# A change to a kernel

A Trainium2 kernel in Tile for eight cores. Each change is traced through the code before it is run; then its result is given, and at the end why.

## The reference

~~~python
import numpy as np
import jax
import jax.numpy as jnp
def _softmax(x, axis=-1):
    return jax.nn.softmax(x, axis=axis)
def _gelu(x):
    return jax.nn.gelu(x, approximate=True)
def _silu(x):
    return jax.nn.silu(x)
def _sigmoid(x):
    return jax.nn.sigmoid(x)
def _layernorm(x, axis=-1, eps=1e-05):
    m = jnp.mean(x, axis=axis, keepdims=True)
    v = jnp.var(x, axis=axis, keepdims=True)
    return (x - m) / jnp.sqrt(v + eps)
def _scatter_add(tgt, idx, src, axis=0):
    return tgt.at[idx].add(src)
def _segment_sum(src, seg, n):
    return jax.ops.segment_sum(src, seg, n)
kernel_name = 'mk_xattn_ffn_d1_seqx_r8_9951dc'
def setup_float32(seed: int=0):
    np.random.seed(seed)
    _w = jnp.asarray
    def _rec_inputs():
        import jax
        import jax.numpy as jnp
        _rk = jax.random.key(0)
        x = -0.000125 + 0.9999 * jax.random.normal(jax.random.fold_in(_rk, 1), (32, 64, 128), jnp.float32)
        _lenS = 64 - jax.random.randint(jax.random.fold_in(_rk, 7), (32,), 0, max(1, 64 // 4) + 1, jnp.int32)
        _lenS2 = 64 - jax.random.randint(jax.random.fold_in(_rk, 8), (32,), 0, max(1, 64 // 4) + 1, jnp.int32)
        _ctx_1024P = jax.random.normal(jax.random.fold_in(_rk, 11), (32, 16, 128), jnp.float32)
        _ctx_1024c = jax.random.dirichlet(jax.random.fold_in(_rk, 511), 0.3 * jnp.ones((16,), jnp.float32), (32, 64))
        _ctx_1024t = jnp.einsum('bsk,bkd->bsd', _ctx_1024c, _ctx_1024P)
        _ctx_1024t = _ctx_1024t * jax.lax.rsqrt(jnp.mean(jnp.square(_ctx_1024t)) + 1e-12) * 0.953939
        ctx_1024 = -1.52775e-05 + 0.999936 * (_ctx_1024t + 0.3 * jax.random.normal(jax.random.fold_in(_rk, 611), (32, 64, 128), jnp.float32))
        return (x, ctx_1024)
    x, ctx_1024 = _rec_inputs()
    def _L0_xattn_setup():
        import jax, jax.numpy as jnp
        import numpy as np
        D_MODEL = 128
        HEAD_SIZE = 128
        CONTEXT_SIZE = 128
        key = jax.random.key(0)
        kq, kk, kv, kwq, kwk, kwv = jax.random.split(key, 6)
        B, S = (32, 128)
        scale = 1.0 / np.sqrt(D_MODEL)
        return {'query': jax.random.normal(kq, (B, S, D_MODEL), dtype=jnp.float32), 'key': jax.random.normal(kk, (B, S, D_MODEL), dtype=jnp.float32), 'value': jax.random.normal(kv, (B, S, D_MODEL), dtype=jnp.float32), 'w_q': jax.random.normal(kwq, (D_MODEL, HEAD_SIZE), dtype=jnp.float32) * scale, 'w_k': jax.random.normal(kwk, (D_MODEL, HEAD_SIZE), dtype=jnp.float32) * scale, 'w_v': jax.random.normal(kwv, (D_MODEL, HEAD_SIZE), dtype=jnp.float32) * scale, 'mask': 1}
    _L0_xattn_all = _L0_xattn_setup()
    _L0_xattn_in = {k: v for k, v in _L0_xattn_all.items() if k in ('w_q', 'w_k', 'w_v')}
    del _L0_xattn_all
    def _L0_ffn_setup():
        import jax, jax.numpy as jnp
        import numpy as np
        D_MODEL = 128
        N_EXPERTS = 8
        TOP_K = 2
        HIDDEN = 4 * D_MODEL
        key = jax.random.key(0)
        ks = jax.random.split(key, 6)
        B, S = (2, 256)
        x = jax.random.normal(ks[0], (B, S, D_MODEL), dtype=jnp.float32)
        shared_w1 = jax.random.normal(ks[1], (HIDDEN, D_MODEL), dtype=jnp.float32) * 0.02
        shared_w2 = jax.random.normal(ks[2], (D_MODEL, HIDDEN), dtype=jnp.float32) * 0.02
        experts_w1 = jax.random.normal(ks[3], (N_EXPERTS, HIDDEN, D_MODEL), dtype=jnp.float32) * 0.02
        experts_w2 = jax.random.normal(ks[4], (N_EXPERTS, D_MODEL, HIDDEN), dtype=jnp.float32) * 0.02
        gate_w = jax.random.normal(ks[5], (N_EXPERTS, D_MODEL), dtype=jnp.float32) * 0.02
        return {'x': x, 'shared_w1': shared_w1, 'shared_w2': shared_w2, 'experts_w1': experts_w1, 'experts_w2': experts_w2, 'gate_w': gate_w}
    _L0_ffn_all = _L0_ffn_setup()
    _L0_ffn_in = {k: v for k, v in _L0_ffn_all.items() if k in ('shared_w1', 'shared_w2', 'experts_w1', 'experts_w2', 'gate_w')}
    del _L0_ffn_all
    return {'x': x, 'ctx_1024': ctx_1024, 'L0_xattn_w_q': _L0_xattn_in['w_q'], 'L0_xattn_w_k': _L0_xattn_in['w_k'], 'L0_xattn_w_v': _L0_xattn_in['w_v'], 'L0_ffn_shared_w1': _L0_ffn_in['shared_w1'], 'L0_ffn_shared_w2': _L0_ffn_in['shared_w2'], 'L0_ffn_experts_w1': _L0_ffn_in['experts_w1'], 'L0_ffn_experts_w2': _L0_ffn_in['experts_w2'], 'L0_ffn_gate_w': _L0_ffn_in['gate_w']}
def reference_float32(x, ctx_1024, L0_xattn_w_q, L0_xattn_w_k, L0_xattn_w_v, L0_ffn_shared_w1, L0_ffn_shared_w2, L0_ffn_experts_w1, L0_ffn_experts_w2, L0_ffn_gate_w):
    import jax
    import jax.numpy as jnp
    def _L0_xattn_ref(query, key, value, w_q, w_k, w_v, mask):
        import jax, jax.numpy as jnp
        import numpy as np
        D_MODEL = 128
        HEAD_SIZE = 128
        CONTEXT_SIZE = 128
        q = jnp.einsum('bsd,dh->bsh', query, w_q)
        k = jnp.einsum('bsd,dh->bsh', key, w_k)
        v = jnp.einsum('bsd,dh->bsh', value, w_v)
        scale = 1.0 / np.sqrt(query.shape[-1]).astype(np.float32)
        scores = jnp.einsum('bqh,bkh->bqk', q, k) * scale
        if mask:
            S = scores.shape[1]
            causal = jnp.tril(jnp.ones((S, S), dtype=bool))
            scores = jnp.where(causal, scores, -jnp.inf)
        attn = jax.nn.softmax(scores, axis=-1)
        out = jnp.einsum('bqk,bkh->bqh', attn, v)
        return out
    def _L0_ffn_ref(x, shared_w1, shared_w2, experts_w1, experts_w2, gate_w):
        import jax, jax.numpy as jnp
        import numpy as np
        D_MODEL = 128
        N_EXPERTS = 8
        TOP_K = 2
        HIDDEN = 4 * D_MODEL
        B, S, D = x.shape
        T = B * S
        x_flat = x.reshape(T, D)
        shared = jnp.einsum('td,dh->th', x_flat, shared_w1.T)
        shared = jnp.einsum('th,hd->td', jax.nn.silu(shared), shared_w2.T)
        gate_logits = x_flat @ gate_w.T
        top_k_gates, top_k_idx = jax.lax.top_k(gate_logits, TOP_K)
        top_k_gates = jax.nn.softmax(top_k_gates, axis=1)
        gates = jnp.zeros((T, N_EXPERTS), dtype=x.dtype)
        gates = gates.at[jnp.arange(T)[:, None], top_k_idx].set(top_k_gates)
        h = jnp.einsum('td,ehd->teh', x_flat, experts_w1)
        expert_out = jnp.einsum('teh,edh->ted', jax.nn.silu(h), experts_w2)
        selected = jnp.einsum('ted,te->td', expert_out, gates)
        return (shared + selected).reshape(B, S, D)
    x = x + _L0_xattn_ref(_layernorm(x, axis=-1), ctx_1024, ctx_1024, L0_xattn_w_q, L0_xattn_w_k, L0_xattn_w_v, 1)
    x = x + _L0_ffn_ref(_layernorm(x, axis=-1), L0_ffn_shared_w1, L0_ffn_shared_w2, L0_ffn_experts_w1, L0_ffn_experts_w2, L0_ffn_gate_w)
    return x
_drawn_inputs = setup_float32
def setup_float32(seed=0):
    import zlib
    import numpy as np
    out = dict(_drawn_inputs(seed))
    spreads = {}
    factors = {}
    for name, (base, spread) in spreads.items():
        noise = np.random.default_rng([zlib.crc32(name.encode()), seed]).standard_normal(out[name].shape)
        drawn = base * np.exp(spread * noise) if base else spread * noise
        out[name] = jnp.asarray(drawn.astype(out[name].dtype))
    for name, factor in factors.items():
        out[name] = (out[name] * factor).astype(out[name].dtype)
    return out
def setup_inputs():
    return {k: jnp.asarray(v).astype(jnp.bfloat16) for k, v in setup_float32(0).items()}
def reference(**inputs):
    out = reference_float32(**{k: v.astype(jnp.float32) for k, v in inputs.items()})
    return jax.tree.map(lambda v: v.astype(jnp.bfloat16), out)
~~~

## The kernel

This version passes the check below.

~~~python
import concourse.bass as bass
from concourse import mybir
from concourse.libnrt import CoreAddress, get_dma_mask_from_physical, logical_to_physical_core_id
BF = mybir.dt.bfloat16
F32 = mybir.dt.float32
U32 = mybir.dt.uint32
ALU = mybir.AluOpType
ACT = mybir.ActivationFunctionType
AX = mybir.AxisListType
ENG = mybir.EngineType
def input_shard_spec():
    eight = ("core_a", "core_b", "hbm")
    return {"x": (eight, None, None), "ctx_1024": (eight, None, None)}
def kernel(tc, ins, outs):
    nc = tc.nc
    P, D, T, E, H, HT = 128, 128, 2, 8, 512, 4
    out = outs[0]
    x_d = ins["x"][:, :, :].rearrange("b s d -> (b s) d").rearrange("(t p) d -> p t d", p=P)
    c_d = ins["ctx_1024"][:, :, :].rearrange("b s d -> (b s) d").rearrange("(t p) d -> p t d", p=P)
    with tc.sbuf_pool(name="sb", bufs=1) as sb, tc.sbuf_pool(name="work", bufs=3) as wk, \
            tc.manual_schedule(engines={ENG.PE, ENG.Activation, ENG.DVE, ENG.Pool, ENG.SP}):
        def t_(shape, dt, name):
            return sb.tile(shape, dt, name=name)
        fps_cm = tc.psum_pool(name="fps", bufs=1)
        fps = fps_cm.__enter__()
        def front(name, shape, dt=F32):
            return fps.tile(shape, dt, name=name, tag="f", bufs=7)
        X = t_([P, T, D], BF, "X")
        cT = t_([P, 1, T * P], BF, "cT")
        wq = t_([P, D], BF, "wq")
        wkk = t_([P, D], BF, "wkk")
        wv = t_([P, D], BF, "wv")
        gw = t_([E, D], BF, "gw")
        w1s = t_([P, 1, H], BF, "w1s")
        w2s = t_([P, HT, D], BF, "w2s")
        w1d = ins["L0_ffn_experts_w1"][:, :, :].rearrange("e h d -> (e h) d")
        w2d = ins["L0_ffn_experts_w2"][:, :, :].rearrange("e d h -> (e d) h")
        G = 4
        w1T = [t_([P, 1, G * H], BF, f"w1T{g}") for g in range(E // G)]
        w2T = [t_([P, HT, G * D], BF, f"w2T{g}") for g in range(E // G)]
        ident = t_([P, P], BF, "ident")
        cen = t_([P, P], BF, "cen")
        mask = t_([P, P], BF, "mask")
        iota = t_([P, E], F32, "iota")
        eps1 = t_([P, 1], F32, "eps1")
        junk = t_([P, 256], BF, "junk")
        NEG = -1e30
        nc.sync.dma_start(out=X[:], in_=x_d)
        nc.sync.dma_start(out=wq[:], in_=ins["L0_xattn_w_q"][:, :])
        nc.sync.dma_start_transpose(out=cT[:], in_=ins["ctx_1024"][:, :, :].rearrange("b s d -> (b s) d"))
        nc.gpsimd.dma_start(out=wkk[:], in_=ins["L0_xattn_w_k"][:, :])
        nc.scalar.preload_act_table_set("natural_log_exp_and_others")
        nc.sync.dma_start_transpose(out=w1s[:], in_=ins["L0_ffn_shared_w1"][:, :])
        nc.sync.dma_start_transpose(out=w1T[0][:], in_=w1d[0:G * H, :])
        nc.sync.dma_start_transpose(out=w2s[:], in_=ins["L0_ffn_shared_w2"][:, :])
        nc.sync.dma_start_transpose(out=w2T[0][:], in_=w2d[0:G * D, :])
        nc.sync.dma_start_transpose(out=w1T[1][:], in_=w1d[G * H:2 * G * H, :])
        nc.sync.dma_start_transpose(out=w2T[1][:], in_=w2d[G * D:2 * G * D, :])
        nc.vector.memset(junk[:], 0.0)
        nc.vector.memset(ident[:], 0.0)
        nc.vector.memset(eps1[:], 1e-5 * D)
        nc.vector.memset(mask[:], 0.0)
        nc.gpsimd.affine_select(out=ident[:], in_=ident[:], compare_op=ALU.not_equal, fill=1.0, base=0, pattern=[[-1, P]], channel_multiplier=1)
        nc.gpsimd.dma_start(out=wv[:], in_=ins["L0_xattn_w_v"][:, :])
        nc.gpsimd.affine_select(out=mask[:], in_=mask[:], compare_op=ALU.is_ge, fill=NEG, base=0, pattern=[[-1, P]], channel_multiplier=1)
        nc.gpsimd.memset(mask[64:128, 0:64], NEG)
        nc.gpsimd.dma_start(out=gw[:], in_=ins["L0_ffn_gate_w"][:, :])
        nc.gpsimd.iota(iota[:], pattern=[[1, E]], base=0, channel_multiplier=0, allow_small_or_imprecise_dtypes=True)
        nc.vector.tensor_scalar_add(cen[:], ident[:], -1.0 / D)
        xtp = front("xtp", [P, T, P], BF)
        dum = fps.tile([P, 512], F32, name="dum", tag="d", bufs=1)
        def spin(n, w=P):
            for _ in range(n):
                nc.tensor.matmul(dum[:, 0:w], lhsT=junk[:, 0:P], rhs=junk[:, 0:w], start=True, stop=True)
        def stats(st, mv, src):
            nc.vector.bn_stats(out=st, in_=src)
            nc.vector.bn_aggr(out=mv, in_=st)
        st1 = t_([P, T, 6], F32, "st1")
        mv1 = t_([P, T, 2], F32, "mv1")
        rs = t_([P, T], F32, "rs")
        lnv = t_([P, T], F32, "lnv")
        wqc = t_([P, P], BF, "wqc")
        xT = t_([P, T, P], BF, "xT")
        qT = t_([P, T, P], BF, "qT")
        kT = t_([P, T, P], BF, "kT")
        V = t_([P, T, P], BF, "V")
        spin(6, 256)
        wqcp = front("wqcp", [P, P])
        ktp = [front(f"ktp{t}", [P, P]) for t in range(T)]
        qtp = [front(f"qtp{t}", [P, P]) for t in range(T)]
        S0 = front("S0", [P, P])
        for t in range(T):
            nc.tensor.transpose(xtp[:, t, :], X[:, t, :], ident[:])
        nc.tensor.matmul(wqcp[:], lhsT=cen[:], rhs=wq[:], start=True, stop=True)
        nc.tensor.matmul(S0[:], lhsT=ident[:], rhs=mask[:], start=True, stop=False)
        for t in range(T):
            nc.vector.bn_stats(out=st1[:, t, :], in_=X[:, t, :])
        nc.vector.tensor_copy(xT[:, 0, :], xtp[:, 0, :])
        for t in range(T):
            nc.vector.bn_aggr(out=mv1[:, t, :], in_=st1[:, t, :])
        nc.scalar.copy(wqc[:], wqcp[:])
        nc.scalar.copy(xT[:, 1, :], xtp[:, 1, :])
        nc.scalar.activation(lnv[:], mv1[:, :, 1], ACT.Ln, bias=eps1[:], scale=float(D))
        S1 = front("S1", [P, P])
        S = [S0, S1]
        vp = front("vp", [P, T, P])
        nc.tensor.matmul(ktp[0][:], lhsT=wkk[:], rhs=cT[:, 0, 0:P], start=True, stop=True)
        nc.tensor.matmul(qtp[0][:], lhsT=wqc[:], rhs=xT[:, 0, :], start=True, stop=True)
        nc.tensor.matmul(ktp[1][:], lhsT=wkk[:], rhs=cT[:, 0, P:2 * P], start=True, stop=True)
        nc.tensor.matmul(qtp[1][:], lhsT=wqc[:], rhs=xT[:, 1, :], start=True, stop=True)
        for t in range(T):
            nc.vector.tensor_copy(kT[:, t, :], ktp[t][:])
            nc.scalar.copy(qT[:, t, :], qtp[t][:])
            if t == 0:
                nc.scalar.activation(rs[:], lnv[:], ACT.Exp, scale=-0.5)
        nrs = t_([P, T], F32, "nrs")
        nc.vector.tensor_scalar_mul(nrs[:], rs[:], -1.0)
        nc.tensor.matmul(S0[:], lhsT=qT[:, 0, :], rhs=kT[:, 0, :], start=False, stop=True)
        nc.tensor.matmul(S1[:], lhsT=ident[:], rhs=mask[:], start=True, stop=False)
        nc.tensor.matmul(S1[:], lhsT=qT[:, 1, :], rhs=kT[:, 1, :], start=False, stop=True)
        for t in range(T):
            nc.tensor.matmul(vp[:, t, :], lhsT=cT[:, 0, t * P:(t + 1) * P], rhs=wv[:], start=True, stop=True)
        spin(5)
        nmr = t_([P, T], F32, "nmr")
        pr = t_([P, T, P], BF, "pr")
        sm = t_([P, T], F32, "sm")
        low = t_([P, P], F32, "low")
        for t in range(T):
            nc.vector.tensor_scalar(low[:], S[t][:], nrs[:, t:t + 1], 3e38, ALU.mult, ALU.min, accum_out=nmr[:, t:t + 1])
        nc.scalar.activation(pr[:, 0, :], S[0][:], ACT.Exp, bias=nmr[:, 0:1], scale=rs[:, 0:1], accum_out=sm[:, 0:1])
        nc.scalar.copy(V[:], vp[:])
        nc.scalar.activation(pr[:, 1, :], S[1][:], ACT.Exp, bias=nmr[:, 1:2], scale=rs[:, 1:2], accum_out=sm[:, 1:2])
        ri = t_([P, T], F32, "ri")
        smb = t_([P, 1], BF, "smb")
        e2 = t_([P, 1], F32, "e2")
        dg = t_([P, P], BF, "dg")
        pT = t_([P, T, P], BF, "pT")
        x2 = t_([P, T, P], F32, "x2")
        st2 = t_([P, T, 6], F32, "st2")
        mv2 = t_([P, T, 2], F32, "mv2")
        r2 = t_([P, T], F32, "r2")
        xn = t_([P, T, P], BF, "xn")
        xnT = t_([P, T, P], BF, "xnT")
        ptp = [front(f"ptp{t}", [P, P], BF) for t in range(T)]
        op1 = front("op1", [P, P])
        gwp = front("gwp", [P, E], BF)
        z0 = front("z0", [P, P])
        gT = t_([P, E], BF, "gT")
        nc.tensor.transpose(ptp[0][:], pr[:, 0, :], ident[:])
        nc.vector.tensor_scalar_mul(dg[:], ident[:], sm[:, 0:1])
        nc.vector.tensor_copy(pT[:, 0, :], ptp[0][:])
        nc.tensor.transpose(gwp[:], gw[:], ident[0:E, 0:E])
        nc.scalar.copy(gT[:], gwp[:])
        spin(1)
        nc.tensor.matmul(z0[:], lhsT=dg[:], rhs=X[:, 0, :], start=True, stop=False)
        spin(1)
        nc.tensor.matmul(z0[:], lhsT=pT[:, 0, :], rhs=V[:, 0, :], start=False, stop=True)
        nc.tensor.transpose(ptp[1][:], pr[:, 1, :], ident[:])
        nc.scalar.copy(pT[:, 1, :], ptp[1][:])
        nc.vector.tensor_copy(smb[:], sm[:, 0:1])
        nc.vector.tensor_scalar(e2[:], smb[:], smb[:], 1e-5, ALU.mult, ALU.mult)
        nc.vector.reciprocal(ri[:, 0:1], smb[:])
        spin(5)
        nc.tensor.matmul(op1[:], lhsT=pT[:, 1, :], rhs=V[:, 1, :], start=True, stop=True)
        spin(7)
        fps_cm.__exit__(None, None, None)
        stats(st2[:, 0, :], mv2[:, 0, :], z0[:])
        nc.vector.reciprocal(ri[:, 1:2], sm[:, 1:2])
        nc.vector.tensor_scalar_mul(x2[:, 0, :], z0[:], ri[:, 0:1])
        nc.vector.scalar_tensor_tensor(x2[:, 1, :], op1[:], ri[:, 1:2], X[:, 1, :], ALU.mult, ALU.add)
        mhalf = t_([P, 1], F32, "mhalf")
        ve = t_([P, 1], F32, "ve")
        nc.gpsimd.memset(mhalf[:], -0.5)
        nc.scalar.activation(lnv[:, 0:1], mv2[:, 0, 1:2], ACT.Ln, bias=e2[:])
        nc.scalar.activation(r2[:, 0:1], lnv[:, 0:1], ACT.Exp, scale=-0.5)
        nc.scalar.preload_act_table_set("silu_and_others")
        nc.vector.tensor_scalar(xn[:, 0, :], z0[:], mv2[:, 0, 0:1], r2[:, 0:1], ALU.subtract, ALU.mult)
        nc.vector.bn_stats(out=st2[:, 1, :], in_=x2[:, 1, :])
        nc.vector.bn_aggr(out=mv2[:, 1, :], in_=st2[:, 1, :])
        nc.vector.tensor_scalar_add(ve[:], mv2[:, 1, 1:2], 1e-5)
        nc.gpsimd.tensor_tensor(r2[:, 1:2], ve[:], mhalf[:], op=ALU.pow)
        every = [t_([P // 2, 8, 2, D], BF, f"every{t}") for t in range(T)]
        with tc.psum_pool(name="ps", bufs=1) as ps:
            def big(name, shape, dt=F32):
                return ps.tile(shape, dt, name=name, tag="h", bufs=3)
            def small(name, shape, dt=F32):
                return ps.tile(shape, dt, name=name, tag="a", bufs=2)
            xnp0 = small("xnp0", [P, P], BF)
            nc.tensor.transpose(xnp0[:], xn[:, 0, :], ident[:])
            h_of = {i: big(f"h{i}", [P, 2, HT, P]) for i in range(2)}
            for k in range(HT):
                nc.tensor.matmul(h_of[1][:, 1, k, :], lhsT=junk[:, 0:P], rhs=junk[:, 0:P], start=True, stop=True)
            nc.vector.tensor_copy(xnT[:, 0, :], xnp0[:])
            nc.vector.tensor_scalar(xn[:, 1, :], x2[:, 1, :], mv2[:, 1, 0:1], r2[:, 1:2], ALU.subtract, ALU.mult)
            lgp = [None, None]
            def logits(t):
                lgp[t] = small(f"lgp{t}", [P, E])
                nc.tensor.matmul(lgp[t][:], lhsT=xnT[:, t, :], rhs=gT[:], start=True, stop=True)
            m8 = t_([P, T, 8], F32, "m8")
            i8 = t_([P, T, 8], U32, "i8")
            idf = t_([P, T, 2], F32, "idf")
            df = t_([P, T], F32, "df")
            th = t_([P, T], F32, "th")
            ga = t_([P, T, 2, E], F32, "ga")
            gs = t_([P, T, E], F32, "gs")
            gd = t_([P, T, E], F32, "gd")
            gates = t_([P, T, E], F32, "gates")
            lg = t_([P, T, E], F32, "lg")
            def route_lg(t):
                nc.vector.tensor_copy(lg[:, t, :], lgp[t][:])
            def route_a(t):
                nc.vector.tensor_tensor(df[:, t:t + 1], m8[:, t, 0:1], m8[:, t, 1:2], op=ALU.subtract)
                nc.vector.max_index(i8[:, t, :], m8[:, t, :], lg[:, t, :])
            def route_hot(t):
                eng = nc.vector if t == 0 else nc.gpsimd
                eng.tensor_copy(idf[:, t, :], i8[:, t, 0:2])
                for k in range(2):
                    eng.tensor_scalar(ga[:, t, k, :], iota[:], idf[:, t, k:k + 1], 0.5, ALU.is_equal, ALU.mult)
                eng.tensor_add(gs[:, t, :], ga[:, t, 0, :], ga[:, t, 1, :])
                eng.tensor_sub(gd[:, t, :], ga[:, t, 0, :], ga[:, t, 1, :])
            def route_act(t):
                nc.scalar.activation(th[:, t:t + 1], df[:, t:t + 1], ACT.Tanh, scale=0.5)
            def route_b(t):
                nc.vector.scalar_tensor_tensor(gates[:, t, :], gd[:, t, :], th[:, t:t + 1], gs[:, t, :], ALU.mult, ALU.add)
            groups = [[(0, -1)], [(0, 0), (0, 1)], [(0, 2), (0, 3)], [(1, -1), (1, 0)], [(1, 1), (1, 2)],
                      [(1, 3), (0, 4)], [(0, 5), (1, 5)], [(0, 6), (1, 4)], [(0, 7), (1, 6)], [(1, 7)]]
            acc = t_([P, T, D], F32, "acc")
            y = [t_([P, D], BF, f"y{t}") for t in range(T)]
            s_of, o_of = {}, {}
            n = len(groups)
            def up(i, only=None):
                if i not in h_of:
                    h_of[i] = big(f"h{i}", [P, 2, HT, P])
                h = h_of[i]
                for j, (t, e) in enumerate(groups[i]):
                    if only is not None and j != only:
                        continue
                    for k in range(HT):
                        if e < 0:
                            w = w1s[:, 0, k * P:(k + 1) * P]
                        else:
                            o = (e % G) * H + k * P
                            w = w1T[e // G][:, 0, o:o + P]
                        nc.tensor.matmul(h[:, j, k, :], lhsT=w, rhs=xnT[:, t, :], start=True, stop=True)
            def silu(i):
                m = len(groups[i])
                s = wk.tile([P, 2, HT, P], BF, name=f"s{i}", tag="s")
                nc.scalar.activation(s[:, 0:m], h_of[i][:, 0:m], ACT.Silu)
                s_of[i] = s
            def down(i):
                m = len(groups[i])
                if i == n - 2:
                    o = [big(f"o{i}a", [P, D])[:], small(f"o{i}b", [P, D])[:]]
                elif i == n - 1:
                    o = [big(f"o{i}", [P, D])[:]]
                else:
                    ot = small(f"o{i}", [P, 2, D])
                    o = [ot[:, j, :] for j in range(m)]
                for j, (t, e) in enumerate(groups[i]):
                    for k in range(HT):
                        if e < 0:
                            w = w2s[:, k, :]
                        else:
                            w = w2T[e // G][:, k, (e % G) * D:(e % G + 1) * D]
                        nc.tensor.matmul(o[j], lhsT=s_of[i][:, j, k, :], rhs=w, start=(k == 0), stop=(k == HT - 1))
                o_of[i] = o
            def fold(i, only=None):
                for j, (t, e) in enumerate(groups[i]):
                    if only is not None and j != only:
                        continue
                    o = o_of[i][j]
                    a = acc[:, t, :]
                    if e < 0:
                        nc.vector.tensor_add(a, o, x2[:, t, :])
                    else:
                        nc.vector.scalar_tensor_tensor(y[t][:] if e == E - 1 else a, o, gates[:, t, e:e + 1], a, ALU.mult, ALU.add)
            xnp1 = small("xnp1", [P, P], BF)
            seen = t_([P, 1], F32, "seen")
            up(0)
            silu(0)
            up(1)
            silu(1)
            logits(0)
            route_lg(0)
            up(2, 0)
            nc.tensor.transpose(xnp1[:], xn[:, 1, :], ident[:])
            up(2, 1)
            nc.vector.max(m8[:, 0, :], lg[:, 0, :])
            nc.vector.tensor_copy(xnT[:, 1, :], xnp1[:])
            route_a(0)
            route_act(0)
            silu(2)
            down(0)
            logits(1)
            route_lg(1)
            route_hot(0)
            fold(0)
            route_b(0)
            for i in range(n):
                if i > 0:
                    down(i)
                if i + 3 < n:
                    up(i + 3)
                    if i + 3 != 4:
                        silu(i + 3)
                if i == 3:
                    route_b(1)
                if i == n - 1:
                    nc.vector.tensor_copy(seen[:], o_of[i][0][:, 0:1])
                if i == 1:
                    nc.vector.max(m8[:, 1, :], lg[:, 1, :])
                    fold(i, 0)
                    route_a(1)
                    route_hot(1)
                    fold(i, 1)
                    route_act(1)
                    silu(4)
                elif i > 1:
                    fold(i)
            out_v = out[:, :, :].rearrange("b s d -> (b s) d").rearrange("(r t a b) d -> t a r (b d)", r=8, t=T, b=2)
            with tc.collective(replica_groups=[list(range(8))], shared_outs=[e[:] for e in every], sems=T) as cc:
                for arm in tc.SwitchCoreId([ENG.Pool, ENG.SP], n=128):
                    me = arm.logical % 8
                    here = int(arm) % 128
                    there = logical_to_physical_core_id(arm.logical - me, arm.node_id_4)
                    to = CoreAddress.from_physical(there)
                    mask_ = get_dma_mask_from_physical(here, there)
                    for t in range(T):
                        pieces = [([y[t][p:p + 1, :]], [bass.Dst(every[t][p // 2:p // 2 + 1, me, p % 2, :], rid=to.rid, pnc=to.pnc, write_sem=cc.sems[t].sem)]) for p in range(P)]
                        cc.remote_dma_fused([bass.RemoteDMATransfer(dma_engine_mask=mask_, pieces=pieces)])
                    if me == 0:
                        n_in = sum(get_dma_mask_from_physical(logical_to_physical_core_id(arm.logical + r, arm.node_id_4), here).bit_count() for r in range(8))
                        for t in range(T):
                            cc.wait_inc(cc.sems[t], n_in, acquire=[every[t][:]])
                            nc.sync.dma_start(out=out_v[t], in_=every[t][:].rearrange("a r b d -> a r (b d)"))
~~~

## The check

Each version is built for the chip and then run in the instruction-level simulator with its race detector on. The run must end, and the outputs must be finite and agree with the reference within bounds. A version can fail by a data race, a semaphore race, a deadlock, NaN or inf, wrong values, a read of memory that it has not written, or a refusal by the build. The simulator fills memory that was never written with NaN and refuses most reads of bytes that still belong to an earlier tile. Tile gives a tile its slot at its first write; tiles of one tag take their slots in the order in which the code first writes them, while other ready work may be reordered; a deadlock over slots is found when the kernel is built. The race detector takes semaphore waits and drains, with what follows from them, as order. Queue order serves between TensorE's matmuls and transposes, except in the row-tile case below; on another engine it does not order a compute instruction's write after an earlier compute instruction's read, whatever the distance. It also counts as data races, when nothing orders them, two engines on one PSUM bank and 32-partition quadrant, reads included; two matmuls from different row tiles of one tiling mode into one bank and quadrant; and two Pool instructions in which different Q7 cores both read or both write the same 16 partitions, the cores being counted from each operand's start partition. A wait on an engine's compute instruction covers its earlier compute instructions. Most reads of SBUF or PSUM bytes last written under another tensor's name are refused, padding included.

## Change 1, to the kernel above

~~~diff
--- before.py
+++ after.py
@@ -326,7 +326,7 @@
                     to = CoreAddress.from_physical(there)
                     mask_ = get_dma_mask_from_physical(here, there)
                     for t in range(T):
-                        pieces = [([y[t][p:p + 1, :]], [bass.Dst(every[t][p // 2:p // 2 + 1, me, p % 2, :], rid=to.rid, pnc=to.pnc, write_sem=cc.sems[t].sem)]) for p in range(P)]
+                        pieces = [([y[t][p*64:p*64 + 64, :]], [bass.Dst(every[t][:, me, p, :], rid=to.rid, pnc=to.pnc, write_sem=cc.sems[t].sem)]) for p in range(2)]
                         cc.remote_dma_fused([bass.RemoteDMATransfer(dma_engine_mask=mask_, pieces=pieces)])
                     if me == 0:
                         n_in = sum(get_dma_mask_from_physical(logical_to_physical_core_id(arm.logical + r, arm.node_id_4), here).bit_count() for r in range(8))
~~~

### Trace

1. The diff has one hunk, the `pieces` list of the send loop.
 - The source slice goes from `y[t][p:p + 1, :]` to `y[t][p*64:p*64 + 64, :]`.
 - The destination goes from `every[t][p // 2:p // 2 + 1, me, p % 2, :]` to `every[t][:, me, p, :]`.
 - The range goes from `P` (128 pieces) to 2.
 - Buffers touched are `y0`, `y1`, `every0`, `every1` and the semaphores `cc.sems[0]`, `cc.sems[1]`. No PSUM bank, pool tag or allocation changes.

2. Shapes and bounds. `y[t]` is `[P, D]` = [128, 128] BF. Piece 0 takes rows 0..63 and piece 1 rows 64..127. `every[t]` is `[P // 2, 8, 2, D]` = [64, 8, 2, 128], so `every[t][:, me, p, :]` is [64, 128] with `p` in {0, 1}. Source and destination both hold 8192 elements of BF. The partition comes from dim 0 on both sides, stepping one row, and the remaining dim is a contiguous 128-element run. The rule of the Trainium skill's SBUF page, that partitions come from dim 0 alone, is met. Nothing runs out of bounds.

3. Coverage. Is any byte of `every[t]` left unwritten? For one `me`, the old list wrote (a, b) = (p // 2, p % 2) for p = 0..127, all 64 x 2 pairs. The new list writes all 64 `a` for b = 0, then all for b = 1. Across `me` = 0..7 the buffer is full and no element is named twice. No NaN follows from a missing write.

4. Semaphores. The receiver waits `cc.wait_inc(cc.sems[t], n_in, acquire=[every[t][:]])`, where `n_in` sums `bit_count()` of the engine masks over eight senders. That count does not contain the number of pieces. In the old code 8 x 128 = 1024 pieces landed per `t`, while eight masks of at most 16 engines give at most 128, so increments go by engine and not by piece. Whether the builder still gives every engine of `mask_` an increment with two pieces of 64 partitions is decided inside `remote_dma_fused`, which is not printed. It stays a residual risk of a hang or a refusal, with no printed line showing one.

5. Ordering of the reads of `y[t]`. The writer is `fold`, with `y[t][:] if e == E - 1 else a`: `y0` in group 8 at (0, 7), `y1` in group 9 at (1, 7). The old pieces together read all 128 rows and so do the new ones, after the same writers. The transfer is still one `RemoteDMATransfer` for each `t`, and no read moves. No new race shows.

6. Which token does each row hold? Input is `"(t p) d -> p t d"` with p=128, so row q of tile t is token t*128 + q of the core's 256. `xT`, the scores, `z0`, `op1`, `xnT` and `acc` keep this order: `down` writes `o[j]` with partitions following the columns of `xnT[:, t, :]`, and `fold` stores lane by lane. Causality fixes the order as well, since `mask[64:128, 0:64]` separates two batch rows of 64 tokens. So `y[t][q]` is token t*128 + q.

7. Which output row does `every` feed? `out_v` is `"(r t a b) d -> t a r (b d)"` with r=8, t=2, b=2, hence a=64. The entry `every[t][a, r, b, :]` goes to row r*256 + t*128 + 2a + b. The store `in_=every[t][:].rearrange("a r b d -> a r (b d)")` keeps a, r, b in place, and neither line is changed.

8. Old mapping by hand: q = 0 goes to (0, 0) and row 0; q = 1 to (0, 1) and row 1; q = 64 to (32, 0) and row 64; q = 127 to (63, 1) and row 127. It is the identity.

9. New mapping: q goes to a = q % 64, b = q // 64, thus row 2*(q % 64) + q // 64. q = 0 gives row 0. q = 1 gives row 2. q = 63 gives row 126. q = 64 gives (0, 1) and row 1. q = 127 gives (63, 1) and row 127. Only q = 0 and q = 127 stay in place.
 Does a later step undo this? The only reader of `every[t]` is the store in step 7, so nothing does. The two batch rows of each tile come out interleaved token by token, while the reference expects them one after the other.

10. Size of the error. Output rows carry the residual `x` of about unit spread plus attention. Two different tokens differ by order one in nearly every element, and 126 of every 128 rows are displaced, so no reasonable bound admits it. The values stay finite, as they are correct rows in wrong places.

11. Weighing. The row permutation is certain on every schedule. The builder's handling of two 64-partition pieces is the only other open point, and no printed line makes it fail. The forecast is that the run ends and the comparison fails on finite, permuted rows.

Verdict before the run: it gives wrong values (chance of passing: 3 in 100).

### Result

The version gave wrong values.

~~~text
AssertionError: relative error 1.321754e+00 > 2e-2
assert 1.32175393908604 < 0.02
~~~

## Trying a fix

Step 9 found it: the new pieces put row q of `y[t]` at a = q % 64, b = q // 64, while `out_v` still reads 2a + b. The relative error 1.321754e+00 over 2e-2 is 126 of 128 rows displaced. The store must read b*64 + a; the pieces stay.

~~~diff
--- before.py
+++ after.py
@@ -318,5 +318,5 @@
                 elif i > 1:
                     fold(i)
-            out_v = out[:, :, :].rearrange("b s d -> (b s) d").rearrange("(r t a b) d -> t a r (b d)", r=8, t=T, b=2)
+            out_v = out[:, :, :].rearrange("b s d -> (b s) d").rearrange("(r t b a) d -> t b a r d", r=8, t=T, b=2)
             with tc.collective(replica_groups=[list(range(8))], shared_outs=[e[:] for e in every], sems=T) as cc:
                 for arm in tc.SwitchCoreId([ENG.Pool, ENG.SP], n=128):
@@ -333,3 +333,4 @@
                         for t in range(T):
                             cc.wait_inc(cc.sems[t], n_in, acquire=[every[t][:]])
-                            nc.sync.dma_start(out=out_v[t], in_=every[t][:].rearrange("a r b d -> a r (b d)"))
+                            for b in range(2):
+                                nc.sync.dma_start(out=out_v[t, b], in_=every[t][:, :, b, :])
~~~

Entry (a, r, b) now goes to row r*256 + t*128 + b*64 + a, so q = b*64 + a lands on its own token. Each store keeps three dims, [64, 8, 128] on both sides, and both stores read bytes inside `acquire=[every[t][:]]`. The four stores write disjoint rows. The sends and `n_in` are untouched. What remains is a refusal of the five-dim view or a fault that the wrong values hid; both look unlikely. Chance of passing: 92 in 100.

The patched version passed the check.

The run confirms the build, the waits and values within bounds; the patched version was not run on a chip. The patch cures the fault: `out_v` now inverts the two-piece placement. It keeps both 64-partition pieces and gives up the single store per `t`, now two, and the 256-element run of `(b d)`, now 128. The two hunks ran only together. No other line reads `every[t]`, so no other place needs mending.

## Why change 1 failed

The deciding rule comes from the code: the send's index map must invert the store's. Before the change a = p // 2, b = p % 2 inverted 2a + b exactly, which protected these lines.

A chip would write the same misplaced rows, since both patterns take partitions from dim 0 as the SBUF page of the Trainium skill requires.

The trace in hindsight. The forecast was right. Step 9 decided it, by setting the new placement against the store of step 7; its sample rows recount correctly, and q = 2*(q % 64) + q // 64 holds only at 0 and 127. Step 4's count of 1024 pieces against at most 128 increments also holds. Step 4 left open the unprinted inside of `remote_dma_fused`; the failing run reached the comparison, and the patched version, with the same sends, passed, which settles in the simulator that two 64-partition pieces build and that the waits are met. Step 10's estimate of order-one differences agrees with the run. No second fault showed.

To carry over. When a gather's per-row pieces are merged into larger blocks, compose the new source-to-buffer index map with the store's rearrange for a few rows, since full coverage and matching shapes do not show that each row keeps its place.
